# A change to a kernel

A Trainium2 kernel in raw Bass. Each change is traced through the code before it is run; then its result is given, and at the end why.

## The inputs

From the reference program:

~~~python
kernel_name = 'mk_macaron_d1_jaxref_r4_0318c1'
_drawn_inputs = setup_inputs
def setup_inputs(seed: int=0):
    np.random.seed(seed)
    _w = jnp.asarray
    def _L0_attn_setup():
        import jax, jax.numpy as jnp
        import numpy as np
        NUM_HEADS = 16
        ROPE_BASE = 10000.0
        QK_GAIN_INIT = 12.0
        EPS = 1e-06
        ROPE_MASK = jnp.asarray(np.tile([1.0, 0.0], NUM_HEADS // 2), dtype=jnp.float32)
        def _rope_cos_sin(seqlen, head_dim, dtype):
            half = head_dim // 2
            inv_freq = ROPE_BASE ** (-jnp.arange(0, half, dtype=jnp.float32) / half)
            theta = jnp.arange(seqlen, dtype=jnp.float32)[:, None] * inv_freq[None, :]
            return (jnp.cos(theta).astype(dtype), jnp.sin(theta).astype(dtype))
        def _apply_rope(t, cos, sin):
            d2 = t.shape[-1] // 2
            t1, t2 = (t[..., :d2], t[..., d2:])
            c = cos[None, :, None, :]
            s = sin[None, :, None, :]
            return jnp.concatenate([t1 * c - t2 * s, t1 * s + t2 * c], axis=-1)
        def _unit_norm(t):
            return t * jax.lax.rsqrt(jnp.sum(t * t, axis=-1, keepdims=True) + EPS)
        key = jax.random.key(seed)
        k0, k1, k2 = jax.random.split(key, 3)
        B, S, Dm = (2, 512, 512)
        x = jax.random.normal(k0, (B, S, Dm), dtype=jnp.float32)
        w_qkv = jax.random.normal(k1, (Dm, 3 * Dm), dtype=jnp.float32) * Dm ** (-0.5)
        w_out = jax.random.normal(k2, (Dm, Dm), dtype=jnp.float32) * Dm ** (-0.5)
        q_gain = jnp.full((NUM_HEADS,), QK_GAIN_INIT, dtype=jnp.float32)
        return {'x': x, 'w_qkv': w_qkv, 'w_out': w_out, 'q_gain': q_gain}
    _L0_attn_in = _L0_attn_setup()
    def _L0_ffn_setup():
        import jax, jax.numpy as jnp
        import numpy as np
        DIM_IN = 512
        DIM_HIDDEN = 2048
        key = jax.random.key(seed)
        k_x, k_g, k_u, k_d = jax.random.split(key, 4)
        s_in = 1.0 / np.sqrt(DIM_IN)
        s_hid = 1.0 / np.sqrt(DIM_HIDDEN)
        x = jax.random.normal(k_x, (4, 512, DIM_IN), dtype=jnp.float32)
        w_gate = jax.random.uniform(k_g, (DIM_HIDDEN, DIM_IN), jnp.float32, -s_in, s_in)
        w_up = jax.random.uniform(k_u, (DIM_HIDDEN, DIM_IN), jnp.float32, -s_in, s_in)
        w_down = jax.random.uniform(k_d, (DIM_IN, DIM_HIDDEN), jnp.float32, -s_hid, s_hid)
        return {'x': x, 'w_gate': w_gate, 'w_up': w_up, 'w_down': w_down}
    _L0_ffn_in = _L0_ffn_setup()
    _d = {'L0_attn_x': _L0_attn_in['x'], 'L0_attn_w_qkv': _L0_attn_in['w_qkv'], 'L0_attn_w_out': _L0_attn_in['w_out'], 'L0_attn_q_gain': _L0_attn_in['q_gain'], 'L0_ffn_w_gate': _L0_ffn_in['w_gate'], 'L0_ffn_w_up': _L0_ffn_in['w_up'], 'L0_ffn_w_down': _L0_ffn_in['w_down']}
    _x0 = _d['L0_attn_x']
    _d['L0_attn_x'] = jax.random.normal(jax.random.fold_in(jax.random.key(seed), 1), (8, 512, 512), dtype=_x0.dtype)
    del _x0
    return _d
def setup_inputs(seed=0):
    import zlib
    import numpy as np
    out = dict(_drawn_inputs(seed))
    spreads = {'L0_attn_q_gain': (12.0, 0.2)}
    factors = {}
    for name, (base, spread) in spreads.items():
        noise = np.random.default_rng([zlib.crc32(name.encode()), seed]).standard_normal(out[name].shape)
        drawn = base * np.exp(spread * noise) if base else spread * noise
        out[name] = jnp.asarray(drawn.astype(out[name].dtype))
    for name, factor in factors.items():
        out[name] = (out[name] * factor).astype(out[name].dtype)
    return out
~~~

## The kernel

This version passes the check below. Parts that the changes do not touch are left out, as marked.

~~~python
import concourse.bass as bass
from concourse import mybir
from concourse.alu_op_type import AluOpType as ALU
ACT = mybir.ActivationFunctionType
AX_X = mybir.AxisListType.X
RMAX = bass.bass_isa.ReduceOp.max
F32, F16, BF16, I32 = mybir.dt.float32, mybir.dt.float16, mybir.dt.bfloat16, mybir.dt.int32
P = 128
B, S, D, H = 8, 512, 512, 16
HD = D // H
HID = 2048
KC = D // P
TT = S // P
# ... lines 14 to 20 stand in the diff
VW = 2 * HD + 2
YW = 2 * HD + 1
SW = P * TT * (TT + 1) // 2
LN_EPS, QK_EPS = 1e-5, 1e-6
LEAST = 2.0 ** -60
# ... lines 26 to 28 left out
def build(nc, x, w_qkv, w_out, q_gain, w_gate, w_up, w_down, rope, out):
# ... lines 30 to 33 left out
    WD = sb("WD", 2 * HC * D, F16)[:, :].rearrange("p (s k n) -> p s k n", s=2, k=HC)
# ... lines 35 to 37 left out
    for name, words in (("xa", TT * D), ("xb", TT * D), ("xt", KC * S), ("qt", HH * S // 2),
                        ("kt", HH * S // 2), ("v", TT * HH * VW // 2), ("work", 3332), ("ffn", 2 * TH + 2 * TH),
                        ("xt2", KC * S), ("yt", S * 2), ("xn", D)):
        place[name] = (at, words)
        at += words
    arena = sb("arena", at, F32)
    def words(name, first=0, n=None):
        a, size = place[name]
        n = size - first if n is None else n
        assert first + n <= size
        return arena[:, a + first:a + first + n]
    def halves(name, first=0, n=None):
        return words(name, first, n).bitcast(F16)
    xa = words("xa").rearrange("p (t d) -> p t d", t=TT)
    xb = words("xb").rearrange("p (t d) -> p t d", t=TT)
    xn = [words("xn"), words("qt", 0, D)]
    XT = [halves(n).rearrange("p (s k n) -> p s k n", s=2, k=KC) for n in ("xt", "xt2")]
    YT = [halves(n, 0, 2 * S).rearrange("p (s k n) -> p s k n", s=2, k=2) for n in ("yt", "xt")]
    QT = halves("qt").rearrange("p (h n) -> p h n", h=HH)
    KT = halves("kt").rearrange("p (h n) -> p h n", h=HH)
    V = halves("v").rearrange("p (t h c) -> p t h c", t=TT, h=HH)
    P32 = words("work", 0, SW)
    PHI = halves("work", SW, SW // 2)
    PLO = halves("work", SW + SW // 2, SW // 2)
    Yf = words("work", 2 * SW, TT * P).rearrange("p (t h c) -> p t h c", t=TT, h=GH)
    Ysb = words("work", 2 * SW + TT * P, TT * YW).rearrange("p (t c) -> p t c", t=TT)
    qs = [words("work", D * i, D) for i in range(2)]
    qn = [words("work", 2 * D + D * i, D) for i in range(2)]
    ropeU = words("work", 4 * D, D // 2)
    ropeV = words("work", 4 * D + D // 2, D // 2)
    STK = halves("work", 5 * D, HH * ST).rearrange("p (h c) -> p h c", h=2 * HH)
    fH = [words("ffn", TH * i, TH) for i in range(2)]
    HP = [[halves("ffn", 2 * TH + TH * q + TH // 2 * i, TH // 2) for q in range(2)] for i in range(2)]
    RAW = [arena[:, 2048 * (i + 1):2048 * (i + 2)].rearrange("p (i d) -> p i d", i=4) for i in range(4)]
    WD32 = arena[:, 2048:2048 + HC * D]
    w0 = place["work"][0]
    assert w0 >= 2048 + HC * D and w0 + KC * 3 * D <= at
# ... lines 75 to 78 left out
    ident = sb("ident", P, F32)
# ... lines 80 to 86 left out
    hscale = sb("hscale", H, F32)
# ... lines 88 to 103 left out
    mhalf = sb("mhalf", 2 * HH, F32)
    ss = sb("ss", 4 * HH, F32)
    ss2 = sb("ss2", 4 * HH, F32)
    rn = sb("rn", 4 * HH, F32)
    mneg = sb("mneg", TT * HH, F32)
    mst = sb("mst", TT * MR, F16)
    yrec = sb("yrec", GH * TT, F32)
    carrier = sb("carrier", 3 * TT, F32)
    lnbias = sb("lnbias", 1, F32)
    psum = nc.alloc_psum_tensor("psum", [P, 8 * 512], F32)
    def ps(b, a=0, n=512):
        return psum[:, b * 512 + a:b * 512 + a + n]
    def ps16(b):
# ... lines 117 to 128 stand in the diff
        def wait(name, n, k, batch=0):
            eng.wait_ge(s[name], it * n + (ahead + batch) * n + k)
        return wait
    def per_step(wait, fill):
        place_of = {fi: j for j, fi in enumerate(stream(fill))}
        def step(name, f, i, back=0):
            j = place_of[f, i] - back
            if fill is not False:
                wait(name, 2 * STEPS, j + 1 - STEPS)
            elif j >= 0:
# ... lines 139 to 145 stand in the diff
        return second[:AHEAD] + first + second[AHEAD:]
    def ffn_units(steps, j):
        n = len(steps)
        down = [("down",) + steps[j - 2]] if j >= 2 else []
        gate, up = ([[(name,) + steps[j]] for name in ("gate", "up")] if j < n else ([], []))
        units = [gate, up, down] if down and down[0][2] == HC else [down, gate, up]
        if 1 <= j <= n:
            units[0] = units[0] + [("gated",) + steps[j - 1]]
            units[1] = units[1] + [("parts",) + steps[j - 1]]
        if down and down[0][2] % HC == HC - 1:
            units[2] = units[2] + [("residual", down[0][1], down[0][2] // HC)]
        if j > n:
            units = [units[0] + units[2]]
        return [u for u in units if u]
    def order(fill):
        o = []
# ... lines 162 to 189 stand in the diff
            o += late.get(i, [])
        pieces = sum(units, [])
        def some(n=1):
            for _ in range(n):
                if pieces:
                    o.extend(pieces.pop(0))
        some(2)
        o += [("stats", 1, 2), ("stats", 1, 3)]
        some(1)
        for hf in range(2):
            for t in range(TT + 1):
                if t < TT:
                    o.append(("qkv", hf, t))
# ... lines 203 to 235 stand in the diff
                if h == GH - 1:
                    o.append(("max rows", hf, 1))
                    some()
# ... lines 239 to 252 stand in the diff
            if name in stages:
                stages[name](a, b)
    with nc.Block() as block:
        @block.sync
        def _(sp):
            def half_of(batch, th):
                return batch[th * TH:(th + 1) * TH, :].rearrange("(t p) d -> p t d", p=P)
            sp.dma_start(ropev, rope.rearrange("(t p) c -> p t c", p=P)).then_inc(s["c_in"], 16)
            sp.dma_start(gain[:, 0:H], q_gain.rearrange("(a n) -> a n", a=1).broadcast_to([P, H])).then_inc(s["c_in"], 16)
            for j in range(8):
                w = (w_gate if j < 4 else w_up)[(j % 4) * 512:(j % 4 + 1) * 512, :]
                if j >= 4:
                    sp.wait_ge(s["w_tr"], j - 3)
                sp.dma_start(RAW[j % 4], w.rearrange("(i p) d -> p i d", p=P)).then_inc(s[f"raw{j % 4}"], 16)
                if j == 3:
                    for t in range(4):
# ... lines 269 to 278 stand in the diff
            for th in range(2):
                sp.wait_ge(s["out_ready"], (B - 1) * TT + 2 * th + 2)
                sp.dma_start(half_of(out[B - 1], th), xb[:, 2 * th:2 * th + 2, :]).then_inc(s[f"stored{th}"], 16)
            for th in range(2):
                sp.wait_ge(s[f"stored{th}"], 16 * B)
        @block.gpsimd
        def _(pool):
# ... lines 286 to 290 left out
            for m in (ident, ident16, identb, maskq, maskk):
# ... lines 292 to 295 left out
            for m in (ident, ident16, identb):
# ... lines 297 to 310 left out
            nc.gpsimd.affine_select(out=krv, in_=krv, compare_op=ALU.is_ge, fill=0.0, base=1,
                                    pattern=[[0, 2], [2, GH], [0, S]], channel_multiplier=-1).then_inc(s["sel_done"], 1)
            pool.wait_ge(s["sel_done"], 1)
            def batch(it, ahead, fill):
                wait = per(pool, it, ahead)
                turns = [0]
                def stats(u, t):
                    wait("var_ready", 12, 4 * u + t + 1)
                    nc.gpsimd.tensor_tensor(rstd[:, t:t + 1], var2[:, t:t + 1], mhalf[:, 0:1], ALU.pow).then_inc(s["rstd_ready"], 1)
# ... lines 320 to 343 left out
        def _(act):
            for j in range(8):
# ... lines 346 to 353 left out
                for k in range(KC):
                    nc.scalar.activation(W[:, 0, k, (j % 4) * 512:(j % 4 + 1) * 512], ps((j % 2) * 4 + k), ACT.Copy).then_inc(s["w_hi"], 1)
            act.wait_ge(s["scales"], 1)
            for q in range(4):
                nc.scalar.activation(WD[:, 0, 4 * q:4 * q + 4, :], WD32[:, 2048 * q:2048 * (q + 1)].rearrange("p (k n) -> p k n", n=D),
                                     ACT.Copy, scale=gscale[:, 0:1]).then_inc(s["wd_hi"], 1)
            nc.scalar.activation(WO[:, 0], RAWO.rearrange("p (k n) -> p k n", k=KC), ACT.Copy, scale=gscale[:, 2:3]).then_inc(s["pro_hi"], 1)
            act.wait_ge(s["pro_lo"], 1)
            nc.scalar.activation(WQ[:, 0], RAWQ.rearrange("p (k n) -> p k n", k=KC), ACT.Copy, scale=gscale[:, 1:2]).then_inc(s["pro_hi"], 1)
            def batch(it, ahead, fill):
                wait = per(act, it, ahead)
                step = per_step(wait, fill)
                def split(u, t):
                    if u < 3:
                        wait("xt_ps", 12, 4 * u + t + 1)
                    else:
                        wait("xt_ps", 12, 8 + t + 1, -1)
                    nc.scalar.activation(XT[u // 2][:, 0, :, t * P:(t + 1) * P], ps(3).rearrange("p (k n) -> p k n", k=KC), ACT.Copy).then_inc(s["xt_hi"], 1)
                def qkv_out(hf, t):
# ... lines 373 to 376 left out
                    nc.scalar.activation(qs[b2], ps(0), ACT.Copy, scale=unscale[:, 1:2]).then_inc(s["qs_done"], 1)
                    nc.scalar.activation(qn[b2], ps(0), ACT.Square, scale=unscale[:, 1:2]).then_inc(s["sq_done"], 1)
                    wait("v_ps", 8, i + 1)
                    nc.scalar.activation(V[:, t, :, HD:2 * HD], ps(1, 0, 256).rearrange("p (h c) -> p h c", c=HD),
                                         ACT.Copy, scale=2.0 ** -17).then_inc(s["vhi_done"], 1)
                def stack(hf, t):
                    i = hf * TT + t
                    wait("rope_done", 8, i + 1)
                    if t:
                        wait("kt_ps", 8, i)
                    q3 = qn[t % 2].rearrange("p (h c) -> p h c", c=HD)
                    nc.scalar.activation(STK[:, :, 0:HD], q3, ACT.Copy)
                    nc.scalar.activation(STK[:, 0:HH, HD:2 * HD], q3[:, 0:HH, :], ACT.Copy)
                    nc.scalar.activation(STK[:, HH:2 * HH, 2 * HD:ST], q3[:, HH:2 * HH, :], ACT.Copy).then_inc(s["st_hi"], 1)
                def stack_out(hf, t):
                    wait("qt_ps", 8, hf * TT + t + 1)
                    nc.scalar.activation(QT[0:ST, :, t * P:(t + 1) * P], ps16(2)[0:ST, :].rearrange("p (h n) -> p h n", h=HH),
                                         ACT.Copy).then_inc(s["qt_ev"], 1)
                def max_rows(hf, g):
                    wait("mt_ps", 4, hf * 2 + g + 1)
                    nc.scalar.activation(QT[ST:ST + MR, g * GH, :], ps16(3)[ST:ST + MR, 0:S], ACT.Copy).then_inc(s["mt_copied"], 1)
# ... lines 398 to 411 stand in the diff
                    if k:
                        wait("ynorm_done", 16, k)
                    nc.scalar.activation(Ysb, ps(3, 0, TT * YW).rearrange("p (t c) -> p t c", t=TT), ACT.Copy).then_inc(s["y_copied"], 1)
                def y_turn(hf, g):
                    k = hf * 2 + g
                    wait("yt_ps", 4, k + 1)
                    nc.scalar.activation(YT[hf][:, 0, g, :], ps(3), ACT.Copy).then_inc(s["yt_hi"], 1)
                def gated(f, i):
                    step("gu_ps", f, i)
                    step("h_lo", f, i, 2)
                    nc.scalar.activation(fH[i % 2], ps(4 + i % 2, 0, TH), ACT.Tanh, scale=tscale[:, i % HC:i % HC + 1]).then_inc(s["tanh_done"], 1)
# ... lines 423 to 426 left out
                run({"split": split, "qkv out": qkv_out, "stack": stack, "stack out": stack_out, "max rows": max_rows,
                     "exp": exp, "y out": y_out, "y turn": y_turn, "gated": gated, "parts": parts}, fill)
# ... lines 429 to 433 left out
        def _(dve):
# ... lines 435 to 445 left out
            g0, g1, g2, g3, g4 = (gain[:, i * H:(i + 1) * H] for i in range(5))
# ... lines 447 to 459 left out
            for j in range(8):
# ... lines 461 to 463 left out
                for k in range(KC):
                    dve.wait_ge(s["w_hi"], 4 * j + k + 1)
                    c = slice((j % 4) * 512, (j % 4 + 1) * 512)
                    V_.tensor_tensor(W[:, 1, k, c], ps((j % 2) * 4 + k), W[:, 0, k, c], ALU.subtract).then_inc(s["w_lo"], 1)
# ... lines 468 to 490 left out
            for q in range(4):
                dve.wait_ge(s["wd_hi"], q + 1)
                V_.scalar_tensor_tensor(out=WD[:, 1, 4 * q:4 * q + 4, :].rearrange("p k n -> p (k n)"), in0=WD32[:, 2048 * q:2048 * (q + 1)], scalar=gscale[:, 0:1],
                                        in1=WD[:, 0, 4 * q:4 * q + 4, :].rearrange("p k n -> p (k n)"), op0=ALU.mult, op1=ALU.subtract).then_inc(s["wd_lo"], 1)
            for W, raw, c, m in ((WO, RAWO, 2, 1), (WQ, RAWQ, 1, 2)):
                dve.wait_ge(s["pro_hi"], m)
                V_.scalar_tensor_tensor(out=W[:, 1].rearrange("p k n -> p (k n)"), in0=raw, scalar=gscale[:, c:c + 1],
                                        in1=W[:, 0].rearrange("p k n -> p (k n)"), op0=ALU.mult, op1=ALU.subtract).then_inc(s["pro_lo"], 1)
            LINKS = 3 * TT * 2 + 2 * TT * 2 + 4 + H * 2
            def batch(it, ahead, fill):
                wait = per(dve, it, ahead)
                step = per_step(wait, fill)
                n = [0]
                def link(ins):
                    n[0] += 1
                    ins.then_inc(s["dve_chain"], 1)
                    wait("dve_chain", LINKS, n[0])
# ... lines 508 to 514 stand in the diff
                    V_.bn_stats(stat[:, 6 * t:6 * t + 6], src[:, t, :]).then_inc(s["dve_chain"], 1)
                    wait("dve_chain", LINKS, n[0])
                    V_.memset(carrier[:, 4 * u + t:4 * u + t + 1], 0.0)
                    link(V_.bn_aggr(mv[:, 2 * t:2 * t + 2], stat[:, 6 * t:6 * t + 6]))
                    V_.tensor_scalar(var2[:, t:t + 1], mv[:, 2 * t + 1:2 * t + 2], LN_EPS, 2.0 ** -18, ALU.add, ALU.mult).then_inc(s["var_ready"], 1)
                def norm(u, t):
                    src = (xa, xa, xb, xb)[u]
                    k, batch = (4 * u + t, 0) if u < 3 else (8 + t, -1)
                    wait("rstd_ready", 12, k + 1, batch)
                    if k >= 2 or fill is not False:
                        wait("xt_ps", 12, k - 1, batch)
                    if t % 2 and u == 2:
                        wait("s2_ps", 16, 16)
                    V_.tensor_scalar(xn[t % 2], src[:, t, :], mv[:, 2 * t:2 * t + 1], rstd[:, t:t + 1], ALU.subtract, ALU.mult).then_inc(s["xn_done"], 1)
                def split(u, t):
                    if u < 3:
                        wait("xt_hi", 12, 4 * u + t + 1)
                    else:
                        wait("xt_hi", 12, 8 + t + 1, -1)
                    c = slice(t * P, (t + 1) * P)
                    V_.tensor_tensor(XT[u // 2][:, 1, :, c], ps(3).rearrange("p (k n) -> p k n", k=KC), XT[u // 2][:, 0, :, c], ALU.subtract).then_inc(s["xt_lo"], 1)
# ... lines 536 to 541 left out
                def parts(f, i):
                    step("h_hi", f, i)
                    V_.tensor_tensor(HP[i % 2][1], fH[i % 2], HP[i % 2][0], ALU.subtract).then_inc(s["h_lo"], 1)
                def residual(f, th):
# ... lines 546 to 550 left out
                def qkv_out(hf, t):
# ... lines 552 to 556 left out
                    V_.scalar_tensor_tensor(out=V[:, t, :, 0:HD], in0=ps(1, 0, 256).rearrange("p (h c) -> p h c", c=HD), scalar=2.0 ** -17,
                                            in1=V[:, t, :, HD:2 * HD], op0=ALU.mult, op1=ALU.subtract).then_inc(s["vlo_done"], 1)
                def unit(hf, t):
                    i, b2 = hf * TT + t, t % 2
                    wait("r_ready", 8, i + 1)
                    link(V_.tensor_tensor(rn[:, 16 * b2:16 * b2 + HH], rn[:, 16 * b2:16 * b2 + HH], gain[:, 4 * H + hf * HH:4 * H + (hf + 1) * HH], ALU.mult))
                    V_.tensor_tensor(qn[b2].rearrange("p (h c) -> p h c", c=HD), qs[b2].rearrange("p (h c) -> p h c", c=HD),
                                     rn[:, 16 * b2:16 * b2 + 16].unsqueeze(2).broadcast_to([P, 2 * HH, HD]), ALU.mult).then_inc(s["qn_done"], 1)
                def stack(hf, t):
                    wait("st_hi", 8, hf * TT + t + 1)
                    q3 = qn[t % 2].rearrange("p (h c) -> p h c", c=HD)
                    V_.tensor_tensor(STK[:, 0:HH, 2 * HD:ST], q3[:, 0:HH, :], STK[:, 0:HH, 0:HD], ALU.subtract)
                    V_.tensor_tensor(STK[:, HH:2 * HH, HD:2 * HD], q3[:, HH:2 * HH, :], STK[:, HH:2 * HH, 0:HD], ALU.subtract).then_inc(s["st_lo"], 1)
                def stack_out(hf, t):
                    wait("kt_ps", 8, hf * TT + t + 1)
                    V_.tensor_copy(KT[0:ST, :, t * P:(t + 1) * P], ps16(3)[0:ST, :].rearrange("p (h n) -> p h n", h=HH)).then_inc(s["kt_ev"], 1)
                mnegv = mneg[:, :].rearrange("p (t h) -> p t h", t=TT)
                mstv = mst[:, :].rearrange("p (t h c) -> p t h c", t=TT, c=2)
                def row_max(hf, h):
                    wait("s1_ps", 16, hf * HH + h + 1)
# ... lines 577 to 583 stand in the diff
                        wait("mt_ps", 4, k)
# ... lines 585 to 596 stand in the diff
                        wait("yt_ps", 4, (hf * HH + h) // GH)
                    yv = Yf[:, :, h % GH, :]
                    link(V_.reciprocal(yrec[:, 0:TT], Ysb[:, :, 2 * HD]))
                    link(V_.tensor_tensor(yv, Ysb[:, :, 0:HD], Ysb[:, :, HD:2 * HD], ALU.add))
                    V_.tensor_tensor(yv, yv, yrec[:, 0:TT].unsqueeze(2).broadcast_to([P, TT, HD]), ALU.mult).then_inc(s["ynorm_done"], 1)
                def y_turn(hf, g):
                    wait("yt_hi", 4, hf * 2 + g + 1)
                    V_.tensor_tensor(YT[hf][:, 1, g, :], ps(3), YT[hf][:, 0, g, :], ALU.subtract).then_inc(s["yt_lo"], 1)
                def out_residual(_, t):
                    wait("op_ps", TT, t + 1)
                    if t % 2 == 0 and fill:
                        wait(f"stored{t // 2}", 16, 16, -1)
# ... lines 609 to 615 stand in the diff
                batch(it, 1, True)
            batch(0, B, None)
        @block.tensor
        def _(pe):
            T_ = nc.tensor
            def three(o, lhs, rhs, first, last):
                T_.matmul(o, lhs(0), rhs(0), start=first, stop=False)
                T_.matmul(o, lhs(0), rhs(1), start=False, stop=False)
                return T_.matmul(o, lhs(1), rhs(0), start=False, stop=last)
            pe.wait_ge(s["c_made"], 1)
            for j in range(8):
# ... lines 627 to 629 left out
                for k in range(KC):
                    for i in range(4):
                        ins = T_.transpose(ps((j % 2) * 4 + k, i * P, P), RAW[j % 4][:, i, k * P:(k + 1) * P], ident[:, :])
# ... lines 633 to 635 left out
            for m in range(16):
# ... lines 637 to 639 left out
                for i in range(4):
                    ins = T_.transpose(ps(m % 8, i * P, P), RAWD[t][:, (4 * q + i) * P:(4 * q + i + 1) * P], ident[:, :])
# ... lines 642 to 645 left out
            def batch(it, ahead, fill):
                wait = per(pe, it, ahead)
                step = per_step(wait, fill)
                bank3 = [("xt_lo", 12, 10, -1) if fill is not False else None]
                scored = [None]
                def take(last, *reader):
# ... lines 652 to 658 stand in the diff
                    for kc in range(KC):
                        ins = T_.transpose(ps(3, kc * P, P), xn[t % 2][:, kc * P:(kc + 1) * P], ident[:, :])
                    ins.then_inc(s["xt_ps"], 1)
                def half_product(f, i, W, at):
                    th, c = i // HC, i % HC
                    for kc in range(KC):
                        ins = three(ps(4 + i % 2, at, TH), lambda q: W[:, q, kc, c * P:(c + 1) * P],
                                    lambda q: XT[f][:, q, kc, th * TH:(th + 1) * TH], kc == 0, kc == KC - 1)
                    return ins
                def gate(f, i):
                    step("gated", f, i, 2)
                    if i % HC == 0:
                        wait("xt_lo", 12, 8 * f + 2 * (i // HC + 1), -f)
                    half_product(f, i, WG, 0)
                def up(f, i):
                    half_product(f, i, WU, TH).then_inc(s["gu_ps"], 1)
                def down(f, i):
                    th, c = i // HC, i % HC
                    step("h_lo", f, i)
                    if c == 0 and th:
                        wait(("x1_done", "out_ready")[f], TT, 2, -f)
                    elif c == 0 and f == 0 and fill:
                        wait("x2_done", TT, TT, -1)
                    for t in range(2):
                        ins = three(ps(6 * f + t), lambda q: HP[i % 2][q][:, t * P:(t + 1) * P], lambda q: WD[:, q, c, :], c == 0, c == HC - 1)
                    ins.then_inc(s["down_done"], 1)
                def qkv(hf, t):
                    i = hf * TT + t
                    if hf == 0:
                        wait("xt_lo", 12, 4 + t + 1)
                    if t:
# ... lines 690 to 696 stand in the diff
                        ins = three(ps(0).rearrange("p (a n) -> p a n", a=2), lambda q: XT[0][:, q, kc, t * P:(t + 1) * P],
                                    lambda q: WQ[:, q, kc, 0:2 * D].rearrange("p (a n) -> p a n", a=2)[:, :, hf * 256:(hf + 1) * 256], kc == 0, kc == KC - 1)
                    ins.then_inc(s["qk_ps"], 1)
                    for kc in range(KC):
# ... lines 701 to 707 stand in the diff
                        wait("qt_ev", 8, i)
                    for h in range(HH):
                        ins = T_.transpose(ps16(2)[0:ST, h * P:(h + 1) * P], STK[:, h, :], ident16[:, :])
                    ins.then_inc(s["qt_ps"], 1)
                    take(bank3, "kt_ev", 8, i + 1)
                    for h in range(HH):
                        ins = T_.transpose(ps16(3)[0:ST, h * P:(h + 1) * P], STK[:, HH + h, :], ident16[:, :])
                    ins.then_inc(s["kt_ps"], 1)
                def scores_max(hf, h):
                    k = hf * HH + h
                    if h == 0:
                        wait("qt_ev", 8, (hf + 1) * TT)
                        wait("kt_ev", 8, (hf + 1) * TT)
                        scored[0] = None
                    take(scored, "smax_done", 16, k + 1)
                    for t in (3, 2, 0, 1):
                        w = (t + 1) * P
                        T_.matmul(ps(0, QSEG[t], w), QT[0:ST, h, t * P:(t + 1) * P], KT[0:ST, h, 0:w], start=True, stop=False)
                        ins = T_.matmul(ps(0, QSEG[t] + t * P, P), identb[:, :], maskq[:, :], start=False, stop=True)
                    ins.then_inc(s["s1_ps"], 1)
                def max_rows(hf, g):
                    wait("mst_done", 4, hf * 2 + g + 1)
                    take(bank3, "mt_copied", 4, hf * 2 + g + 1)
                    for t in range(TT):
                        ins = T_.transpose(ps16(3)[ST:ST + MR, t * P:(t + 1) * P], mst[:, t * MR:(t + 1) * MR], ident16[:, :])
                    ins.then_inc(s["mt_ps"], 1)
                def scores(hf, h):
# ... lines 735 to 741 stand in the diff
                        ins = T_.matmul(ps(0, KSEG[t], P), identb[:, :], maskk[:, :], start=False, stop=True)
# ... lines 743 to 749 stand in the diff
                            c = KSEG[kt] + (t - kt) * P
                            T_.matmul(ps(3, t * YW, YW), PHI[:, c:c + P], V[:, kt, h, 0:YW], start=kt == 0, stop=False)
                            ins = T_.matmul(ps(3, t * YW + HD, HD + 1), PLO[:, c:c + P], V[:, kt, h, HD:YW], start=False, stop=kt == t)
                    ins.then_inc(s["pv_ps"], 1)
                def y_turn(hf, g):
                    k = hf * 2 + g
                    wait("ynorm_done", 16, GH * (k + 1))
                    take(bank3, "yt_lo", 4, k + 1)
                    for t in range(TT):
                        ins = T_.transpose(ps(3, t * P, P), Yf[:, t].rearrange("p h c -> p (h c)"), ident[:, :])
                    ins.then_inc(s["yt_ps"], 1)
                def out_chunks(t, chunks):
                    for kc in chunks:
                        ins = three(ps(t % 3), lambda q: YT[kc // 2][:, q, kc % 2, t * P:(t + 1) * P], lambda q: WO[:, q, kc, :], kc == 0, kc == KC - 1)
                    return ins
                def out_part(_, t):
                    if t == 3:
# ... lines 767 to 778 stand in the diff
            with pe.Fori(0, B - 1) as it:
                batch(it, 1, True)
            batch(0, B, None)
_INS = ["L0_attn_x", "L0_attn_w_qkv", "L0_attn_w_out", "L0_attn_q_gain", "L0_ffn_w_gate", "L0_ffn_w_up", "L0_ffn_w_down"]
def rope_table():
# ... lines 784 to 789 left out
def kernel(**inputs):
# ... lines 791 to 795 left out
    for name in _INS:
        a = np.ascontiguousarray(inputs[name])
        arrays[f"in_{name}"] = a
        args.append(nc.dram_tensor(f"in_{name}", a.shape, F32, kind="ExternalInput").ap())
    arrays["rope_table"] = rope_table()
    args.append(nc.dram_tensor("rope_table", (S, 64), F32, kind="ExternalInput").ap())
    args.append(nc.dram_tensor("out", (B, S, D), F32, kind="ExternalOutput").ap())
# ... lines 803 to 805 left out
~~~

## The check

Each version is built for the chip and then run in the instruction-level simulator with its race detector on. The run must end, and the outputs must be finite and agree with the reference within bounds. A version can fail by a data race, a semaphore race, a deadlock, NaN or inf, wrong values, a read of memory that it has not written, or a refusal by the build. The simulator fills memory that was never written with NaN and refuses most reads of bytes that still belong to an earlier tile.

## Change 1, to the kernel above

~~~diff
--- before.py
+++ after.py
@@ -14,7 +14,7 @@
 HC = HID // P
 HH = H // 2
 TH = S // 2
-QKV_UNITS = ((2, 2, 3, 4, 4), (2, 2, 3, 4, 4))
+QKV_UNITS = (2, 2, 3, 3, 1)
 GH = 4
 ST = 3 * HD
 MR = 2 * GH
@@ -117,12 +117,13 @@
         return psum[:, b * 512:(b + 1) * 512].bitcast(F16)
     QSEG = {3: 0, 2: 512, 0: 896, 1: 1024}
     KSEG = {0: 0, 1: 512, 3: 896, 2: 1024}
+    PCOLS = (slice(0, 512), slice(512, SW))
     names = """c_in raw0 raw1 raw2 raw3 down_in qkv_in out_in c_made wscaled wsent w_tr w_hi w_lo
         dn_tr dn_st gmax_in gmax_all scales wd_hi wd_lo sel_done pro_hi pro_lo dve_pro pool_pro
-        x_loaded stored0 stored1 x1_done x2_done out_ready var_ready rstd_ready xn_done xt_ps xt_hi xt_lo
+        x_in0 x_in1 stored0 stored1 x1_done x2_done out_ready var_ready rstd_ready xn_done xt_ps xt_hi xt_lo
         qk_ps v_ps qs_done sq_done vhi_done vlo_done ssq_ready r_ready qn_done rope_done
         st_hi st_lo qt_ps kt_ps qt_ev kt_ev s1_ps smax_done mst_done mt_ps mt_copied mrow_done
-        s2_ps exp_done phi_done plo_done pv_ps y_copied ynorm_done yt_ps yt_hi yt_lo op_ps
+        s2_ps phi_done plo_done pv_ps y_copied ynorm_done yt_ps yt_hi yt_lo op_ps
         gu_ps tanh_done a_done gated h_hi h_lo down_done dve_chain pool_chain"""
     s = {n: nc.alloc_semaphore(n) for n in names.split()}
     def per(eng, it, ahead):
@@ -139,7 +140,7 @@
                 wait(name, 2 * STEPS, j + 1)
         return step
     STEPS = 2 * HC
-    AHEAD = 4
+    AHEAD = 2
     def stream(fill):
         first = [(0, i) for i in range(STEPS)] if fill is not None else []
         second = [(1, i) for i in range(STEPS)] if fill is not False else []
@@ -162,28 +163,27 @@
         steps = stream(fill)
         units = [ffn_units(steps, j) for j in range(len(steps) + 2)]
         if fill is None:
-            before = {0: [("norm", 3, 2)], 1: [("split", 3, 2), ("norm", 3, 3)], 2: [("split", 3, 3)]}
+            before = {0: [("norm", 3, 2), ("turn", 3, 2), ("norm", 3, 3), ("split", 3, 2)], 1: [("turn", 3, 3), ("split", 3, 3)]}
             for j, point in enumerate(units):
                 o += sum(point, []) + before.get(j, [])
             return o
         def point():
             o.extend(sum(units.pop(0), []))
-        lead = [[("norm", 3, 2)], [("split", 3, 2), ("norm", 3, 3)], [("split", 3, 3), ("stats", 0, 0)],
-                [("norm", 0, 0), ("stats", 0, 1)]]
         if fill:
-            for stages in lead:
-                point()
-                o += stages
-            rest = units.pop(0)
-            o += rest.pop(0) + [("split", 0, 0), ("norm", 0, 1), ("split", 0, 1)]
-            o += sum(rest, [])
+            (g0, u0), (a0, g1, u1), (d0, g2, u2) = (units.pop(0) for _ in range(3))
+            o += [("stats", 0, 0)] + g0 + [("norm", 3, 2), ("stats", 0, 1)]
+            o += u0 + [("turn", 3, 2), ("norm", 3, 3), ("split", 3, 2)]
+            o += a0 + g1 + [("turn", 3, 3), ("norm", 0, 0), ("split", 3, 3)]
+            o += u1 + [("turn", 0, 0), ("norm", 0, 1), ("split", 0, 0)]
+            o += d0 + [("turn", 0, 1), ("split", 0, 1)] + g2 + u2
         else:
-            o += [("stats", 0, 0), ("stats", 0, 1), ("norm", 0, 0), ("norm", 0, 1), ("split", 0, 0), ("split", 0, 1)]
+            o += [("stats", 0, 0), ("stats", 0, 1), ("norm", 0, 0), ("turn", 0, 0), ("norm", 0, 1), ("split", 0, 0),
+                  ("turn", 0, 1), ("split", 0, 1)]
             point()
-        late = {0: [("stats", 0, 2)], 1: [("norm", 0, 2), ("stats", 0, 3)], 2: [("split", 0, 2), ("norm", 0, 3)],
-                3: [("split", 0, 3)],
-                HC + 2: [("stats", 1, 0)], HC + 3: [("norm", 1, 0), ("stats", 1, 1)], HC + 4: [("split", 1, 0)],
-                HC + 5: [("norm", 1, 1)], HC + 6: [("split", 1, 1)]}
+        late = {0: [("stats", 0, 2)], 1: [("norm", 0, 2), ("turn", 0, 2), ("stats", 0, 3)],
+                2: [("split", 0, 2), ("norm", 0, 3), ("turn", 0, 3)], 3: [("split", 0, 3)],
+                HC + 2: [("stats", 1, 0)], HC + 3: [("norm", 1, 0), ("turn", 1, 0), ("stats", 1, 1)], HC + 4: [("split", 1, 0)],
+                HC + 5: [("norm", 1, 1), ("turn", 1, 1)], HC + 6: [("split", 1, 1)]}
         for i in range(STEPS + 2):
             if i:
                 point()
@@ -203,33 +203,46 @@
                 if t:
                     o.append(("unit", hf, t - 1))
                 if hf == 0 and t == 0:
-                    o += [("norm", 1, 2), ("norm", 1, 3), ("split", 1, 2), ("split", 1, 3)]
+                    o += [("norm", 1, 2), ("turn", 1, 2), ("norm", 1, 3), ("split", 1, 2)]
                 if t < TT:
                     o.append(("qkv out", hf, t))
-                if hf == 1 and t == 0:
-                    o.append(("y turn", 0, 1))
-                some(QKV_UNITS[hf][t])
+                else:
+                    some(2)
+                if t == 0:
+                    o += [("y turn", 0, 1)] if hf else []
+                    some()
+                    o += [] if hf else [("turn", 1, 3), ("split", 1, 3)]
                 if t:
-                    o += [("stack", hf, t - 1), ("stack out", hf, t - 1)]
+                    o.append(("stack", hf, t - 1))
+                some(QKV_UNITS[t])
+                if t:
+                    o += [("stack turn", hf, t - 1), ("stack out", hf, t - 1)]
+            some()
             for h in range(GH):
                 o += [("scores max", hf, h), ("row max", hf, h)]
+                if h == GH - 1:
+                    o.append(("maxima", hf, 0))
+                    some()
                 some()
             o.append(("max rows", hf, 0))
-            some()
             for h in range(HH):
                 o.append(("scores", hf, h))
                 if h == GH + 1:
+                    o.append(("exp", hf, h))
+                    some()
                     o.append(("y turn", hf, 0))
                     some()
                 if h:
                     o.append(("values", hf, h - 1))
                 if h != GH + 1:
+                    o.append(("exp", hf, h))
                     some()
-                o.append(("exp", hf, h))
                 if h < GH:
                     o += [("scores max", hf, GH + h), ("row max", hf, GH + h)]
+                    if h == GH - 1:
+                        o.append(("maxima", hf, 1))
                     some(2)
-                else:
+                elif h != GH + 1:
                     some()
                 if h:
                     o.append(("y out", hf, h - 1))
@@ -239,14 +252,12 @@
             some()
             o += [("values", hf, HH - 1), ("y out", hf, HH - 1)]
         o += [("out part", 0, 0), ("out part", 0, 1), ("y turn", 1, 1)]
-        some()
-        o.append(("out part", 0, 2))
         while pieces:
             some()
-        o += [("out", 0, 0), ("out residual", 0, 0), ("stats", 2, 0),
-              ("out", 0, 1), ("out residual", 0, 1), ("stats", 2, 1), ("norm", 2, 0),
-              ("out", 0, 2), ("out residual", 0, 2), ("stats", 2, 2), ("norm", 2, 1), ("split", 2, 0),
-              ("out part", 0, 3), ("split", 2, 1), ("out", 0, 3), ("out residual", 0, 3), ("stats", 2, 3)]
+        o += [("out part", 0, 2), ("out", 0, 0), ("out residual", 0, 0), ("stats", 2, 0),
+              ("out", 0, 1), ("out residual", 0, 1), ("norm", 2, 0), ("out", 0, 2), ("stats", 2, 1),
+              ("out part", 0, 3), ("turn", 2, 0), ("norm", 2, 1), ("out residual", 0, 2), ("split", 2, 0),
+              ("out", 0, 3), ("turn", 2, 1), ("out residual", 0, 3), ("split", 2, 1), ("stats", 2, 2), ("stats", 2, 3)]
         return o
     def run(stages, fill):
         for name, a, b in order(fill):
@@ -269,10 +280,12 @@
                         sp.dma_start(RAWD[t], w_down[t * P:(t + 1) * P, :]).then_inc(s["down_in"], 16)
             sp.dma_start(RAWQ.rearrange("p (k n) -> p k n", k=KC), w_qkv.rearrange("(k p) n -> p k n", p=P)).then_inc(s["qkv_in"], 16)
             sp.dma_start(RAWO.rearrange("p (k n) -> p k n", k=KC), w_out.rearrange("(k p) n -> p k n", p=P)).then_inc(s["out_in"], 16)
-            sp.dma_start(xa, x[0].rearrange("(t p) d -> p t d", p=P)).then_inc(s["x_loaded"], 16)
+            for th in range(2):
+                sp.dma_start(xa[:, 2 * th:2 * th + 2, :], half_of(x[0], th)).then_inc(s[f"x_in{th}"], 16)
             with sp.Fori(0, B - 1) as it:
-                sp.wait_ge(s["x2_done"], it * TT + TT)
-                sp.dma_start(xa, x[it + 1].rearrange("(t p) d -> p t d", p=P)).then_inc(s["x_loaded"], 16)
+                for th in range(2):
+                    sp.wait_ge(s["x2_done"], it * TT + 2 * th + 2)
+                    sp.dma_start(xa[:, 2 * th:2 * th + 2, :], half_of(x[it + 1], th)).then_inc(s[f"x_in{th}"], 16)
                 for th in range(2):
                     sp.wait_ge(s["out_ready"], it * TT + 2 * th + 2)
                     sp.dma_start(half_of(out[it], th), xb[:, 2 * th:2 * th + 2, :]).then_inc(s[f"stored{th}"], 16)
@@ -398,14 +411,14 @@
                 def exp(hf, h):
                     k = hf * HH + h
                     wait("s2_ps", 16, k + 1)
-                    if k:
-                        wait("plo_done", 16, k)
-                    nc.scalar.activation(P32, ps(0, 0, SW), ACT.Exp, bias=lnbias[:, 0:1],
-                                         scale=hscale[:, k:k + 1]).then_inc(s["exp_done"], 1)
-                    if k:
-                        wait("pv_ps", 16, k)
-                    nc.scalar.activation(PHI, ps(0, 0, SW), ACT.Exp, bias=lnbias[:, 0:1],
-                                         scale=hscale[:, k:k + 1]).then_inc(s["phi_done"], 1)
+                    for m, c in enumerate(PCOLS):
+                        if k:
+                            wait("plo_done", 32, 2 * k - 1 + m)
+                        nc.scalar.activation(P32[:, c], ps(0, 0, SW)[:, c], ACT.Exp, bias=lnbias[:, 0:1], scale=hscale[:, k:k + 1])
+                        if k and m == 0:
+                            wait("pv_ps", 16, k)
+                        nc.scalar.activation(PHI[:, c], ps(0, 0, SW)[:, c], ACT.Exp, bias=lnbias[:, 0:1],
+                                             scale=hscale[:, k:k + 1]).then_inc(s["phi_done"], 1)
                 def y_out(hf, h):
                     k = hf * HH + h
                     wait("pv_ps", 16, k + 1)
@@ -508,7 +521,7 @@
                 def stats(u, t):
                     src = (xa, xa, xb)[u]
                     if u == 0:
-                        wait("x_loaded", 16, 16)
+                        wait(f"x_in{t // 2}", 16, 16)
                     else:
                         wait(f"x{u}_done", TT, t + 1)
                     n[0] += 1
@@ -577,7 +590,7 @@
                     for t in range(TT):
                         ins = V_.tensor_reduce(mnegv[:, t, h:h + 1], ps(0, QSEG[t], (t + 1) * P), AX_X, ALU.max, negate=True)
                     ins.then_inc(s["smax_done"], 1)
-                def max_rows(hf, g):
+                def maxima(hf, g):
                     k = hf * 2 + g
                     wait("smax_done", 16, hf * HH + (g + 1) * GH)
                     if k:
@@ -585,12 +598,14 @@
                     src = mnegv[:, :, g * GH:(g + 1) * GH]
                     link(V_.tensor_scalar(mstv[:, :, :, 0], src, 2.0 ** -12, None, ALU.mult))
                     V_.scalar_tensor_tensor(out=mstv[:, :, :, 1], in0=src, scalar=2.0 ** -12, in1=mstv[:, :, :, 0], op0=ALU.mult, op1=ALU.subtract).then_inc(s["mst_done"], 1)
-                    wait("mt_copied", 4, k + 1)
+                def max_rows(hf, g):
+                    wait("mt_copied", 4, hf * 2 + g + 1)
                     V_.tensor_copy(QT[ST:ST + MR, g * GH + 1:(g + 1) * GH, :],
                                    QT[ST:ST + MR, g * GH, :].unsqueeze(1).broadcast_to([MR, GH - 1, S])).then_inc(s["mrow_done"], 1)
                 def exp(hf, h):
-                    wait("phi_done", 16, hf * HH + h + 1)
-                    V_.tensor_tensor(PLO, P32, PHI, ALU.subtract).then_inc(s["plo_done"], 1)
+                    for m, c in enumerate(PCOLS):
+                        wait("phi_done", 32, 2 * (hf * HH + h) + m + 1)
+                        V_.tensor_tensor(PLO[:, c], P32[:, c], PHI[:, c], ALU.subtract).then_inc(s["plo_done"], 1)
                 def y_out(hf, h):
                     wait("y_copied", 16, hf * HH + h + 1)
                     if h % GH == 0 and hf * HH + h:
@@ -609,7 +624,7 @@
                     V_.scalar_tensor_tensor(out=xb[:, t, :], in0=ps(t % 3), scalar=unscale[:, 2:3], in1=xa[:, t, :], op0=ALU.mult, op1=ALU.add).then_inc(s["x2_done"], 1)
                 run({"stats": stats, "norm": norm, "split": split, "gated": gated, "parts": parts, "residual": residual,
                      "qkv out": qkv_out, "unit": unit, "stack": stack, "stack out": stack_out, "row max": row_max,
-                     "max rows": max_rows, "exp": exp, "y out": y_out, "y turn": y_turn, "out residual": out_residual}, fill)
+                     "maxima": maxima, "max rows": max_rows, "exp": exp, "y out": y_out, "y turn": y_turn, "out residual": out_residual}, fill)
                 assert fill is None or n[0] == LINKS, (n[0], LINKS)
             batch(0, 0, False)
             with dve.Fori(0, B - 1) as it:
@@ -652,7 +667,7 @@
                     if last[0]:
                         wait(*last[0])
                     last[0] = reader
-                def norm(u, t):
+                def turn(u, t):
                     k, batch = (4 * u + t, 0) if u < 3 else (8 + t, -1)
                     wait("xn_done", 12, k + 1, batch)
                     take(bank3, "xt_lo", 12, k + 1, batch)
@@ -690,7 +705,7 @@
                         wait("sq_done", 8, i)
                         wait("vlo_done", 8, i)
                     elif hf:
-                        wait("phi_done", 16, HH)
+                        wait("phi_done", 32, 2 * HH)
                     else:
                         wait("x1_done", TT, TT)
                     for kc in range(KC):
@@ -701,7 +716,7 @@
                         ins = three(ps(1, 0, 256), lambda q: XT[0][:, q, kc, t * P:(t + 1) * P],
                                     lambda q: WQ[:, q, kc, 2 * D + hf * 256:2 * D + (hf + 1) * 256], kc == 0, kc == KC - 1)
                     ins.then_inc(s["v_ps"], 1)
-                def stack(hf, t):
+                def stack_turn(hf, t):
                     i = hf * TT + t
                     wait("st_lo", 8, i + 1)
                     if t:
@@ -735,7 +750,7 @@
                     k = hf * HH + h
                     if h % GH == 0:
                         wait("mrow_done", 4, k // GH + 1)
-                    take(scored, "phi_done", 16, k + 1)
+                    take(scored, "phi_done", 32, 2 * (k + 1))
                     for t in (0, 1, 3, 2):
                         w = (TT - t) * P
                         T_.matmul(ps(0, KSEG[t], w), KT[0:ST + MR, h, t * P:(t + 1) * P], QT[0:ST + MR, h, t * P:S], start=True, stop=False)
@@ -743,7 +758,7 @@
                     ins.then_inc(s["s2_ps"], 1)
                 def values(hf, h):
                     k = hf * HH + h
-                    wait("plo_done", 16, k + 1)
+                    wait("plo_done", 32, 2 * (k + 1))
                     take(bank3, "y_copied", 16, k + 1)
                     for t in range(TT):
                         for kt in range(t + 1):
@@ -767,12 +782,12 @@
                         wait("x2_done", TT, 1)
                     elif t == 0:
                         wait("yt_lo", 4, 3)
-                        wait("phi_done", 16, 16)
+                        wait("phi_done", 32, 32)
                     out_chunks(t, range(KC - 1))
                 def out_product(_, t):
                     wait("yt_lo", 4, 4)
                     out_chunks(t, [KC - 1]).then_inc(s["op_ps"], 1)
-                run({"norm": norm, "gate": gate, "up": up, "down": down, "qkv": qkv, "stack": stack, "scores max": scores_max,
+                run({"turn": turn, "gate": gate, "up": up, "down": down, "qkv": qkv, "stack turn": stack_turn, "scores max": scores_max,
                      "max rows": max_rows, "scores": scores, "values": values, "y turn": y_turn,
                      "out part": out_part, "out": out_product}, fill)
             batch(0, 0, False)
~~~

### Trace

1. Hunks in diff order.
 - `QKV_UNITS` becomes one tuple.
 - `PCOLS` cuts the 1280 score columns at 512. `exp_done` and `x_loaded` go; `x_in0`/`x_in1` arrive.
 - `AHEAD` goes from 4 to 2.
 - `order`: the lead is rebuilt; PE's `norm` becomes `turn`; `stack turn` and `maxima` appear; `exp` moves ahead of its pieces and, at `h == GH + 1`, ahead of `values`; the tail is reordered.
 - Sync: x loads in halves of `xa`.
 - ACT and DVE `exp`: two parts each; `phi_done` and `plo_done` count 32 per batch.
 - DVE: `stats` waits `x_in{t // 2}`; `max_rows` is split.
 - PE: renames and doubled counts in `qkv`, `scores`, `values`, `out_part`.

2. Lead unpacking. Unit 0 is [gate, up], two parts. Unit 1 is [gated 0], [gate 1, parts 0], [up 1], three. Unit 2 is [down 0, gated 1], [gate 2, parts 1], [up 2], three. The unpack fits. With `AHEAD = 2`, stream place 2 is (0,0), so gate (0,0) is in `g2`, behind `("split", 0, 1)`; its `xt_lo` count of 2 is met. Units popped in the first batch: 1 + 33 = 34 = 32 + 2. The loop index still matches first-stream step i, so `late` keeps its meaning: stats (1,0) at HC+2 follows the residual at HC+1.

3. norm/turn. `xn` has two slots, and norm k waits `xt_ps` k-1, which is turn k-2. Norm (3,3), k = 11, needs turn (2,1), in the previous batch's tail. Norm (0,0) needs turn (3,2), placed before it. Turn (3,3) takes bank 3 after `xt_lo` from split (3,2), also placed before. At the tail, turn (2,1) needs split (2,0), which stands two entries earlier. The slot in `qt` used by xn[1] at (1,3) is read by turn (1,3) at t = 0; stack out (0,0) comes at t = 1, after `qt_ps`. All references point backward.

4. Half loads. `xa` tiles 0,1 are last read by out residual 0,1, and Sync waits `x2_done` it*4+2, then it*4+4. Stats (0,0) waits `x_in0` and stats (0,2) waits `x_in1`. Each semaphore has one load in flight, because the next needs a later `x2_done`. Closed.

5. Two-part exp, data side. At head k, part 0 of P32 waits `plo_done` 2k-1, the first part of head k-1; part 1 waits 2k. PHI waits `pv_ps` k at part 0, covering both parts. DVE writes PLO after `phi_done` 2k+1 and 2k+2, which follow that same wait. PE takes 2(k+1). The P32 write without an increment stands before the PHI activation on ScalarE, whose queue the Trainium skill's PSUM page calls strict FIFO. No race shows.

6. maxima. k = 1 waits `mt_ps` 1, given by max rows (0,0), placed before scores 0. The link count stays 4 per batch. `mst_done` precedes PE's `max_rows`. Closed.

7. stack and stack turn. ACT's `stack` at t waits `kt_ps` i, from stack turn t-1, earlier in the order. STK overlays Yf, and at hf = 1 ACT's `y turn` (0,1), which waits `yt_ps`, precedes stack (1,0). Closed.

8. The moved `exp`, at h = GH + 1 = 5, batch 0, hf = 0, with `pieces` empty. The order there is:
 scores 5; exp 5; y turn (0,0); values 4; scoring of later heads does not occur for h ≥ 4; y out 4.
 Question: does anything before values 4 on PE, or inside it, need ACT to pass exp 5?

9. ACT side. exp(0,5) has k = 5. `wait("s2_ps", 16, 6)` is met by scores 5. Part 0 waits `plo_done` 9, met by the first part of DVE exp 4. P32 part 0 is issued. Then `if k and m == 0: wait("pv_ps", 16, k)` asks for 5. Values 0 to 3 have given 4 increments; the fifth is values(0,4). ACT stands there, with `y turn` (0,0) behind it in its program.

10. PE side. y_turn(0,0): `ynorm_done` 4 comes from y out 0..3, the last in iteration h = 4, before this point. `take(bank3, "yt_lo", 4, k + 1)` waits the earlier reader, `y_copied` 4, also met. The transposes run and `yt_ps` becomes 1. The stored reader is now ("yt_lo", 4, 1). Next is values(0,4): `plo_done` 10 is met by exp 4, then `take(bank3, "y_copied", 16, 5)` performs `if last[0]: wait(*last[0])`, so PE waits `yt_lo` ≥ 1.

11. Who gives `yt_lo` 1? Only DVE's `y_turn`, after `wait("yt_hi", 4, 1)`. `yt_hi` comes only from ACT's `y_turn`, after exp 5 in ACT's program. DVE also stands earlier, in exp 5, on `phi_done` 11, which ACT has not given. The cycle is values 4 → yt_lo → yt_hi → ACT past exp 5 → pv_ps 5 → values 4.

12. Could something release it? Ffn pieces do not take bank 3, and in this first batch there are none. In the old order values 4 preceded exp 5, so ACT's y turn was ahead of exp 5 and the chain was open. For every other h, no y turn stands behind exp h and ahead of `values` h-1, so only h = 5 closes the loop.

13. Weighing. Buffers, counts and units elsewhere hold on the printed lines. The cycle in steps 9 to 11 is independent of timing and is reached in batch 0, half 0, before any output store. The forecast is a hang with ACT on `pv_ps`, PE on `yt_lo` and DVE on `phi_done`.

Verdict before the run: it deadlocks (chance of passing: 2 in 100).

### Result

The version deadlocked.

~~~text
DeadlockException: Deadlock detected!
simulate(): machine quiescent with 59 timeline(s) still parked — deadlock:
  core 0 I-11708: parked on SemWait { wait: SyncWait { sync_type: semaphore, id: 131, ant_name: Some("x2_done"), wait_mode: sem_ge_reg, wait_value: None, wait_reg: Some("SP_tmp_81") }, receive_overhead_ns: 0 }
  core 0 I-214: parked on SemWait { wait: SyncWait { sync_type: semaphore, id: 145, ant_name: Some("ssq_ready"), wait_mode: sem_ge_imm, wait_value: Some(5), wait_reg: None }, receive_overhead_ns: 35 }
  core 0 I-2837: parked on SemWait { wait: SyncWait { sync_type: semaphore, id: 162, ant_name: Some("phi_done"), wait_mode: sem_ge_imm, wait_value: Some(11), wait_reg: None }, receive_overhead_ns: 7 }
[cut]
~~~

## Trying a fix

Step 11 found this fault. The message's `phi_done` 11 is 2 * 5 + 0 + 1, DVE's wait in part 0 of exp 5; `x2_done` is Sync's. The cut text hides the other two waits. The repair must put `y turn` (hf, 0) and `values` 4 before `exp` 5.

~~~diff
--- before.py
+++ after.py
@@ -229,13 +229,10 @@
                 o.append(("scores", hf, h))
                 if h == GH + 1:
-                    o.append(("exp", hf, h))
-                    some()
                     o.append(("y turn", hf, 0))
                     some()
                 if h:
                     o.append(("values", hf, h - 1))
-                if h != GH + 1:
-                    o.append(("exp", hf, h))
-                    some()
+                o.append(("exp", hf, h))
+                some()
                 if h < GH:
                     o += [("scores max", hf, GH + h), ("row max", hf, GH + h)]
~~~

At h = 5 the order becomes y turn, a piece, values 4, exp 5, a piece. ACT and DVE can finish the y turn, so `yt_lo` 1 releases values 4 and its `pv_ps` 5 releases exp 5. The iteration still takes two pieces. The split counts, half loads, lead and tail recount cleanly. The remaining risk is a fault behind the hang, in a later batch or in a stage on the left-out lines. Chance of passing: 85 in 100.

The patched version passed the check.

The run confirms that the moved stages were the fault; no chip ran the patched version. The patch cures the ring but gives up `exp` 5 ahead of the y turn and its piece. "The repair must put `y turn` (hf, 0) and `values` 4 before `exp` 5" is too strong: `values` is a PE stage and `exp` an ACT and DVE stage, so the y turn before `exp` 5 breaks the ring. The patch is one hunk, and no run tested it with only the y turn moved.

## Why change 1 failed

The deciding rule comes from the code: each engine meets its waits in program order, and `take` makes PE wait for the previous reader of bank 3 before its next use. Before the change, the y turn stood ahead of `exp` at h = GH + 1, so ACT and DVE could release bank 3 before ACT asked for the product of `values`. A chip would hang too: the Trainium skill's page on debugging hangs lists unsatisfiable semaphore waits as a cause (not run).

The trace in hindsight. The forecast was right, and steps 9 to 11 decided it. Recounted, their numbers hold: four `pv_ps` increments, reader `y_copied` 4, and in step 2 the 34 units popped in the first batch. The orders that step 12 compares are right, but its "so" is not: ACT runs no `values` stage, and its y turn was ahead of `exp` 5 because the order listed `y turn` before `exp`. The deciding steps rest on printed lines. The first result tests steps 3 to 7 only in part, since that version stopped at head 5 of the first half of batch 0. The patched version leaves the half loads, the split maxima and the norm/turn order as they are, and it passes.

To carry over. When a stage is moved within an order shared by several engines, follow each wait of that stage against what now stands behind it on the same engine, including the reader recorded by a bank hand-over such as `take(bank3, ...)`.
